# A change to a kernel

A Trainium2 kernel in raw Bass. Each change is traced through the code before it is run; then its result is given, and at the end why.

## The inputs

From the reference program:

~~~python
kernel_name = 'mk_vit_tower_d1_tok_img1024_r4_948af3'
~~~

The reference program's inputs, by name, type and shape:

~~~text
x: float32 [16, 3, 96, 96]
L0_tok_W: float32 [256, 768]
L0_tok_b: float32 [256]
L0_tok_cls_token: float32 [1, 1, 256]
L0_tok_pos_enc: float32 [1, 37, 256]
L0_attn_wq: float32 [256, 256]
L0_attn_wk: float32 [256, 256]
L0_attn_wv: float32 [256, 256]
L0_attn_wo: float32 [256, 256]
L0_ffn_gate_w: float32 [8, 256]
L0_ffn_w_gate: float32 [1024, 256]
L0_ffn_w_up: float32 [1024, 256]
L0_ffn_w_down: float32 [256, 1024]
L0_ffn_A1: float32 [8, 16, 256]
L0_ffn_B1: float32 [8, 1024, 16]
L0_ffn_A3: float32 [8, 16, 256]
L0_ffn_B3: float32 [8, 1024, 16]
L0_ffn_A2: float32 [8, 16, 1024]
L0_ffn_B2: float32 [8, 256, 16]
~~~

## The kernel

This version passes the check below. Parts that the changes do not touch are left out, as marked.

~~~python
from contextlib import ExitStack
import numpy as np
import concourse.bass as bass
from concourse import mybir
ALU = mybir.AluOpType
ACT = mybir.ActivationFunctionType
AX_X = mybir.AxisListType.X
F32 = mybir.dt.float32
F32R = mybir.dt.float32r
BF16 = mybir.dt.bfloat16
P = 128
IMAGES, CHANNELS, SIDE, PATCH = 16, 3, 96, 16
D = 256
F = 1024
EXPERTS, RANK = 8, 16
GRID = SIDE // PATCH
ROWS = GRID * GRID + 1
HALVES = 2
HALF_IMAGES = IMAGES // HALVES
GROUP_IMAGES = 3
GROUPS = -(-HALF_IMAGES // GROUP_IMAGES)
GR = GROUP_IMAGES * ROWS
GRE = GR + 1
HT = HALF_IMAGES * ROWS
HP = GROUPS * GR
HPE = HP + 1
KX = CHANNELS * PATCH * PATCH // P
KD = D // P
FT = F // P
EPS = 1e-5
SCORE_SCALE = float(D) ** -0.5
LORA_SCALE = 2.0
FAR = -1e30
LEAST = 1.1754944e-38
C_ID, C_MASK = 0, P
C_COS = C_MASK + GRE
C_SIN = C_COS + ROWS
C_ORDER = C_SIN + ROWS
C_ALL = C_ORDER + EXPERTS * EXPERTS
M_QK = 0
M_A13 = M_QK + KD * 4 * P
M_GATE = M_A13 + KD * 2 * P
M_B2 = M_GATE + KD * EXPERTS
M_ALL = M_B2 + KD * P
T_UP = 0
T_B13 = T_UP + 2 * KD * P
T_A2 = T_B13 + 2 * P
T_DOWN = T_A2 + P
T_ALL = T_DOWN + KD * P
NS = HALVES * FT
UP_PAIRS_FROM = FT + 5
WARM_UP = 8
PIECES = ((0, 1, 2, 4, KX), (0, 2, 4, KX))
EARLY_IN = (1, 2, 3)
STAGES = 5
STAGE = T_ALL
def vit_block(nc, patches, embed_w, value_w, small_w, ffn_w, const, table, out):
    ctx = ExitStack()
    with ctx:
        def sb(name, shape, dt=F32, where=ctx):
            return where.enter_context(nc.sbuf_tensor(name, shape, dt))
        def pair(name, cols, where=ctx):
            return [sb(f"{name}_{part}", [P, cols], F32R, where) for part in ("hi", "lo")]
        def sem(name):
            return ctx.enter_context(nc.semaphore(name))
        def as_f32(ap):
            return ap.bitcast(F32)
        cst = sb("cst", [P, C_ALL])
# ... lines 69 to 98 left out
        mask = [sb(f"mask{h}", [P, 2, HT]) for h in range(HALVES)]
        weight = sb("weight", [P, 2, HT])
        slot_in = sb("slot_in", [P, 2, 2, HT])
        slot_inr = pair("slot_inr", 4 * HT)
        zeros = slot_inr[0][:, 0:512]
        act_ring = sb("act_ring", [P, 2, 2, HT])
        actr = [pair(f"actr{i}", 2 * HT) for i in range(2)]
        mix_ring = sb("mix_ring", [P, 2, HT])
        mixr = [pair(f"mixr{i}", HT) for i in range(2)]
# ... lines 108 to 126 left out
        bank = [ctx.enter_context(nc.psum_tensor(f"bank{i}", [P, 512], F32)) for i in range(8)]
        def part_of(parts, a, b):
            return [p[:, a:b] for p in parts]
        def embed_load(i):
            at = [k * D for k in PIECES[0][i:i + 2]]
            return (f"w{i}", embed_w[:, at[0]:at[1]], part_of(embed, *at))
        def patch_load(h, i):
            at = [k * HP for k in PIECES[h][i:i + 2]]
            return (f"x{h}_{i}", patches[:, h, at[0]:at[1]], part_of(xhalf[h], *at))
        LOADS = [load for i in range(len(PIECES[0]) - 1) for load in (embed_load(i), patch_load(0, i))]
        LOADS += [patch_load(1, 0), patch_load(1, 1)]
        half_qk = M_A13 // 2
        LOADS += [("q_w", small_w[:, 0:half_qk], part_of(small, 0, half_qk)),
                  ("k_w", small_w[:, half_qk:M_A13], part_of(small, half_qk, M_A13)),
                  ("valout", value_w, part_of(valout, 0, 2 * KD * D)), patch_load(1, 2)]
        LOADS += [("rest_w", small_w[:, M_A13:M_ALL], part_of(small, M_A13, M_ALL))]
        LOADS += [(f"ffn{t}", ffn_w[:, t, :], part_of(ffn[t], 0, T_ALL)) for t in range(FT)]
        NAMES = [name for name, *_ in LOADS]
        EARLY = len(early_at)
        def place_of(i):
            return (i, 1) if i < EARLY else (EARLY + (i - EARLY) % STAGES, (i - EARLY) // STAGES + 1)
        places = early_at + stage
        load_at = {name: (places[place_of(i)[0]][:, 0:src.shape[1]], src, parts)
                   for i, (name, src, parts) in enumerate(LOADS)}
        loaded = [sem(f"place{i}_loaded") for i in range(len(places))]
        hi_done = sem("staged_hi_done")
        lo_done = {name: sem(f"{name}_lo_done") for name in NAMES}
        s_const, s_table = sem("const_loaded"), sem("table_loaded")
        s_rows, s_ident, s_pads, s_mhalf = sem("table_summed"), sem("ident_bf_ready"), sem("pads_cleared"), sem("minus_half_ready")
        tok_mm, tok_copied, resid_ready = sem("tok_mm"), sem("tok_copied"), sem("resid_ready")
        vo_mm, vo_hi, vo_lo = sem("vo_mm"), sem("vo_hi_ready"), sem("vo_lo_ready")
        stats_ready, moments_ready, spread_ready = sem("stats_ready"), sem("moments_ready"), sem("spread_ready")
        rstd_ready, xnorm_ready, shift_ready = sem("rstd_ready"), sem("xnorm_ready"), sem("shift_ready")
        xT_mm, xT_hi, xT_lo = sem("xT_mm"), sem("xT_hi_ready"), sem("xT_lo_ready")
        qk_mm, rot_read, rot_ready = sem("qk_mm"), sem("rot_read"), [sem("queries_rotated"), sem("keys_rotated")]
        qk_hi, queries_lo, keys_lo = sem("qk_hi_ready"), sem("queries_lo_ready"), sem("keys_lo_ready")
        v_mm, v_hi, v_lo = sem("v_mm"), sem("v_hi_ready"), sem("v_lo_ready")
        s_mm, s_masked, s_negtop = sem("scores_mm"), sem("scores_masked"), sem("neg_top_ready")
        p_ready, inv_ready = sem("probs_ready"), sem("inv_total_ready")
        pT_mm, pT_hi, pT_lo, pv_mm = sem("pT_mm"), sem("pT_hi_ready"), sem("pT_lo_ready"), sem("pv_mm")
        h2_ready = sem("h2_ready")
        gate_mm, ranks_mm, logits_ready = sem("gate_mm"), sem("ranks_mm"), sem("logits_ready")
        gap_ready, tanh_ready, slots_ready = sem("gap_ready"), sem("gap_tanh_ready"), sem("slots_ready")
        chosen_ready = sem("chosen_ready")
        ranks_ready = sem("ranks_ready")
        mask_mm, mask_ready = sem("mask_mm"), sem("mask_ready")
        weight_mm, weight_ready = sem("weight_mm"), sem("weight_ready")
        slot_in_ready, slot_hi, slot_lo = sem("slot_in_ready"), sem("slot_hi_ready"), sem("slot_lo_ready")
        mask2_ready = sem("mask2_ready")
        gate1_mm, up1_mm, gate2_mm, up2_mm = sem("gate1_mm"), sem("up1_mm"), sem("gate2_mm"), sem("up2_mm")
        silu1, silu2, act1, act2 = sem("silu1_done"), sem("silu2_done"), sem("act1_done"), sem("act2_done")
        actw, act_hi, act_lo = sem("act_weighted"), sem("act_hi_ready"), sem("act_lo_ready")
        mixed, mix_hi, mix_lo = sem("mixed"), sem("mix_hi_ready"), sem("mix_lo_ready")
        down_mm, low_mm = sem("down_mm"), sem("low_mm")
        low_masked, low_ready, low_hi, low_lo = sem("low_masked"), sem("low_ready"), sem("low_hi_ready"), sem("low_lo_ready")
        y_mm, y_act, y_dve, s_out = sem("y_mm"), sem("y_act_copied"), sem("y_dve_copied"), sem("stored")
        s_chain = sem("dve_chain")
        s_warm, s_zeros = sem("table_warm"), sem("zeros_ready")
        ident = cst[:, C_ID:C_ID + P]
        def tok_psum(h, g):
            return bank[g][0:GR, 0:D] if h == 0 else bank[4 + g // 2][0:GR, (g % 2) * D:(g % 2) * D + D]
        vo_bank = bank[1]
        def up_bank(n, w):
            return bank[4 * (n % 2) * (n == 1 or n >= UP_PAIRS_FROM) + w]
        low_bank = bank[2:4]
        def y_bank(h, m):
            return bank[(4, 6)[h] + m]
        def xT_bank(n, k):
            return bank[(0, 4, 0, 6)[n] + k]
        def rope_bank(s, parity):
            return bank[(6, 2)[s] + parity]
        def v_bank(h, g):
            return bank[(0, 6)[h] + g // 2][0:GR, (g % 2) * D:(g % 2) * D + D]
        def score_bank():
            return bank[2]
        def pT_bank():
            return bank[3]
        def rank_bank(h, w):
            return bank[(4, 6)[h] + w]
        def mask_bank(s):
            return bank[6 + s]
        def weight_bank(h, s):
            return bank[(4, 6)[h] + s]
        def logit_psum(h):
            return rank_bank(h, 1)[0:GR, HT:HT + GROUPS * EXPERTS]
        def group_rows(g):
            return min(GR, HT - g * GR)
        block = ctx.enter_context(nc.Block())
        @block.sync
        def _(sp):
            for i, name in enumerate(NAMES):
                if i >= EARLY + STAGES:
                    sp.wait_ge(hi_done, i - STAGES + 1)
                    sp.wait_ge(lo_done[NAMES[i - STAGES]], 1)
                slot, src, _parts = load_at[name]
                sp.dma_start(slot, src).then_inc(loaded[place_of(i)[0]], 16)
                if name == f"x0_{len(PIECES[0]) - 2}":
                    sp.dma_start(table_sb[:], table).then_inc(s_table, 16)
                elif name == "x1_1":
                    sp.dma_start(cst[:], const).then_inc(s_const, 16)
            for h in range(HALVES):
# ... lines 228 to 233 left out
        def _(pool):
            def inv_std(n):
                for g in range(GROUPS):
                    pool.wait_ge(spread_ready, GROUPS * n + g + 1)
                    nc.gpsimd.tensor_tensor(rstd[:, n % 2, g:g + 1], spread[:, n % 2, g:g + 1], minus_half[:, 0:1],
                                            ALU.pow).then_inc(rstd_ready, 1)
            def lo_part(name):
                pool.wait_ge(hi_done, NAMES.index(name) + 1)
                slot, _src, (hi, lo) = load_at[name]
                nc.gpsimd.tensor_tensor(lo, slot, as_f32(hi), ALU.subtract).then_inc(lo_done[name], 1)
            def embed_rows():
                pool.wait_ge(s_rows, 1)
                for g in range(GROUPS):
                    pool.wait_ge(tok_copied, g + 1)
                    nc.gpsimd.tensor_tensor(resid[1][:, g, :], resid[1][:, g, :], table_sb[:, 0, :],
                                            ALU.add).then_inc(resid_ready, 1)
            def rotated(h, s):
                pool.wait_ge(rot_read, 8 * h + 4 * (s + 1))
                nc.gpsimd.tensor_tensor(rot[s][0][:], rot[s][0][:], rot[s][1][:], ALU.subtract).then_inc(rot_ready[s], 1)
                nc.gpsimd.tensor_tensor(rot[s][2][:], rot[s][2][:], rot[s][3][:], ALU.add).then_inc(rot_ready[s], 1)
            def qk_lo_part(h, s):
                for parity in range(2):
                    pool.wait_ge(qk_hi, 4 * h + 2 * s + parity + 1)
                    at = (2 * parity + s) * HPE
                    nc.gpsimd.tensor_tensor(qk[1][:, at:at + HT], rot[s][2 * parity][:],
                                            as_f32(qk[0][:, at:at + HT]), ALU.subtract).then_inc((queries_lo, keys_lo)[s], 1)
            def second_mask(h):
                pool.wait_ge(slot_in_ready, 4 * (h + 1))
                nc.gpsimd.tensor_tensor(mask[h][:, 1, :], mask[h][:, 1, :], mask[h][:, 0, :],
                                        ALU.add).then_inc(mask2_ready, 1)
            def weigh_slot(n, slot):
                pool.wait_ge(weight_ready, 2 * (n // FT + 1))
                pool.wait_ge((act1, act2)[slot], n + 1)
                at = act_ring[:, n % 2, slot, :]
                nc.gpsimd.tensor_tensor(at, at, weight[:, slot, :], ALU.mult).then_inc(actw, 1)
            def mix(n):
                for slot in range(2):
                    weigh_slot(n, slot)
                pool.wait_ge(actw, 2 * (n + 1))
                if n >= 2:
                    pool.wait_ge(mix_hi, n - 1)
                    pool.wait_ge(mix_lo, n - 1)
                nc.gpsimd.tensor_tensor(mix_ring[:, n % 2, :], act_ring[:, n % 2, 0, :],
                                        act_ring[:, n % 2, 1, :], ALU.add).then_inc(mixed, 1)
            nc.gpsimd.memset(as_f32(zeros), 0.0).then_inc(s_zeros, 1)
            nc.gpsimd.memset(minus_half[:], -0.5).then_inc(s_mhalf, 1)
            pool.wait_ge(s_mhalf, 1)
# ... lines 281 to 287 left out
            for i in range(4):
                for part in qk:
                    last = nc.gpsimd.memset(as_f32(part[:, i * HPE + HT:(i + 1) * HPE]), 0.0)
            last.then_inc(s_pads, 1)
            lo_part("x1_2")
# ... lines 293 to 304 left out
            lo_part("ffn3")
            for n in range(NS - 1):
                mix(n)
                if n == 2:
# ... lines 309 to 313 left out
                elif n == 7:
                    second_mask(1)
                if n == NS - 2:
                    weigh_slot(n + 1, 0)
        @block.scalar
        def _(act):
            act.wait_ge(s_mhalf, 1)
            nc.scalar.activation(neg_top[:], minus_half[:], ACT.Exp).then_inc(s_warm, 1)
            def hi_part(name):
                i = NAMES.index(name)
                at, count = place_of(i)
                act.wait_ge(loaded[at], 16 * count)
                if name == f"ffn{EARLY_IN[0]}":
                    for first in NAMES[:EARLY]:
                        act.wait_ge(lo_done[first], 1)
                slot, _src, (hi, _lo) = load_at[name]
                nc.scalar.activation(hi, slot, ACT.Copy).then_inc(hi_done, 1)
            def embed_copy():
                for g in range(GROUPS):
                    act.wait_ge(tok_mm, GROUPS + max(g + 1, 2))
                    nc.scalar.activation(resid[1][:, g, :], tok_psum(1, g), ACT.Copy).then_inc(tok_copied, 1)
            def normalise(n):
                act.wait_ge(shift_ready, n // 2 + 1)
                for g in range(GROUPS):
                    nc.scalar.activation(xnorm[1][:, g, :], resid[1][:, g, :], ACT.Identity, bias=shift[:, g:g + 1],
                                         scale=rstd[:, 1, g:g + 1]).then_inc(xnorm_ready, 1)
            def xT_hi_part(n):
                act.wait_ge(xT_mm, n + 1)
                for k in range(KD):
                    nc.scalar.activation(xT[n % 2][0][:, k * HPE:k * HPE + HP], xT_bank(n, k)[:, 0:HP],
                                         ACT.Copy).then_inc(xT_hi, 1)
            def v_hi_part(h):
                act.wait_ge(v_mm, h + 1)
                if h:
                    act.wait_ge(pv_mm, GROUPS * h)
                for g in range(GROUPS):
                    nc.scalar.activation(val[0][0:GR, g * D:(g + 1) * D], v_bank(h, g), ACT.Copy).then_inc(v_hi, 1)
            def qk_hi_part(h, s):
                if h and s == 0:
                    act.wait_ge(s_mm, h)
                for parity in range(2):
                    act.wait_ge(rot_ready[s], 2 * h + parity + 1)
                    at = (2 * parity + s) * HPE
                    nc.scalar.activation(qk[0][:, at:at + HT], rot[s][2 * parity][:], ACT.Copy).then_inc(qk_hi, 1)
            def exp_scores(h):
                act.wait_ge(s_negtop, h + 1)
                if h:
                    act.wait_ge(inv_ready, h)
                for g in range(GROUPS):
                    nc.scalar.activation(scores[:, g, :], scores[:, g, :], ACT.Exp, bias=neg_top[:, g:g + 1],
                                         accum_out=total[:, g:g + 1]).then_inc(p_ready, 1)
            def pT_hi_part(h):
                act.wait_ge(pT_mm, h + 1)
                if h:
                    act.wait_ge(pv_mm, GROUPS * h)
                nc.scalar.activation(probsT[0][0:GR, :], pT_bank()[0:GR, 0:HP], ACT.Copy).then_inc(pT_hi, 1)
            def ranks_copy(h):
                act.wait_ge(ranks_mm, h + 1)
                if h:
                    act.wait_ge(slot_in_ready, 4 * h)
                for w in range(2):
                    nc.scalar.activation(ranks[:, w, :], rank_bank(h, w)[:, 0:HT], ACT.Copy).then_inc(ranks_ready, 1)
            def gap_to_tanh(h):
                act.wait_ge(gap_ready, h + 1)
                nc.scalar.activation(gap_tanh[:], gap[:], ACT.Tanh, scale=0.5).then_inc(tanh_ready, 1)
            def mask_copy(h):
                act.wait_ge(mask_mm, h + 1)
                for s in range(2):
                    nc.scalar.activation(mask[h][:, s, :], mask_bank(s)[:, 0:HT], ACT.Copy,
                                         scale=LORA_SCALE).then_inc(mask_ready, 1)
            def weight_copy(h):
                act.wait_ge(weight_mm, h + 1)
                if h:
                    act.wait_ge(actw, 2 * FT)
                for s in range(2):
                    nc.scalar.activation(weight[:, s, :], weight_bank(h, s)[:, 0:HT], ACT.Copy).then_inc(weight_ready, 1)
            def slot_hi_part(h):
                if h:
                    act.wait_ge(up2_mm, FT)
                for s in range(2):
                    for w in range(2):
                        act.wait_ge(slot_in_ready, 4 * h + 2 * s + w + 1)
                        at = slice((2 * s + w) * HT, (2 * s + w + 1) * HT)
                        nc.scalar.activation(slot_inr[0][:, at], slot_in[:, s, w, :], ACT.Copy).then_inc(slot_hi, 1)
            def silu(n, slot):
                if slot == 0:
                    act.wait_ge(gate1_mm, n + 1)
                    if n >= 2:
                        act.wait_ge(mixed, n - 1)
                        act.wait_ge(act_lo, n - 1)
                else:
                    act.wait_ge(gate2_mm, n + 1)
                nc.scalar.activation(act_ring[:, n % 2, slot, :], up_bank(n, 0)[:, 0:HT],
                                     ACT.Silu).then_inc((silu1, silu2)[slot], 1)
            def hi_parts(n):
                act.wait_ge(actw, 2 * (n + 1))
                if n >= 2:
                    act.wait_ge(down_mm, n - 1)
                nc.scalar.activation(actr[n % 2][0][:], act_ring[:, n % 2, :, :].rearrange("p s t -> p (s t)"),
                                     ACT.Copy).then_inc(act_hi, 1)
                act.wait_ge(mixed, n + 1)
                nc.scalar.activation(mixr[n % 2][0][:], mix_ring[:, n % 2, :], ACT.Copy).then_inc(mix_hi, 1)
            def low_hi_part(h):
                act.wait_ge(low_ready, h + 1)
                nc.scalar.activation(lowr[0][:], low_sum, ACT.Copy).then_inc(low_hi, 1)
            def y_copy(h):
                act.wait_ge(y_mm, KD * h + 1)
                nc.scalar.activation(yT[:, 0, :], y_bank(h, 0)[:, 0:HT], ACT.Copy).then_inc(y_act, 1)
            for name in NAMES[:NAMES.index("x1_0")]:
                hi_part(name)
            hi_part("x1_0")
            hi_part("x1_1")
            hi_part("q_w")
            hi_part("k_w")
            xT_hi_part(0)
            hi_part("valout")
            hi_part("x1_2")
            hi_part("rest_w")
            act.wait_ge(s_pads, 1)
            qk_hi_part(0, 0)
            act.wait_ge(vo_mm, 1)
            nc.scalar.activation(vo[0][:], vo_bank[:, :], ACT.Copy).then_inc(vo_hi, 1)
            qk_hi_part(0, 1)
            hi_part("ffn0")
            embed_copy()
            exp_scores(0)
            v_hi_part(0)
            pT_hi_part(0)
            normalise(1)
            hi_part("ffn1")
            xT_hi_part(1)
            hi_part("ffn2")
            hi_part("ffn3")
            xT_hi_part(2)
            hi_part("ffn4")
            qk_hi_part(1, 0)
            hi_part("ffn5")
            ranks_copy(0)
            qk_hi_part(1, 1)
            mask_copy(0)
            slot_hi_part(0)
            gap_to_tanh(0)
            hi_part("ffn6")
            exp_scores(1)
            weight_copy(0)
            for n in range(NS + 1):
                if n == FT:
                    slot_hi_part(1)
                if n < NS:
                    silu(n, 0)
                if n >= 1:
# ... lines 465 to 467 left out
                if n == 0:
                    v_hi_part(1)
                if n < NS:
                    silu(n, 1)
                if n == 0:
# ... lines 473 to 489 left out
        def _(dve):
            chain = [0]
            def link(ins):
                chain[0] += 1
                ins.then_inc(s_chain, 1)
                dve.wait_ge(s_chain, chain[0])
            def lo_part(name):
                dve.wait_ge(hi_done, NAMES.index(name) + 1)
                slot, _src, (hi, lo) = load_at[name]
                nc.vector.tensor_tensor(lo, slot, as_f32(hi), ALU.subtract).then_inc(lo_done[name], 1)
            def moments_behind(h, n, g, written):
                if 1 <= g <= GROUPS:
                    dve.wait_ge(written, GROUPS * h + g)
                    nc.vector.bn_stats(stats[:, n % 2, g - 1, :], resid[h][:, g - 1, :]).then_inc(stats_ready, 1)
                if g >= 2:
                    dve.wait_ge(stats_ready, GROUPS * n + g - 1)
                    if n >= 2:
                        dve.wait_ge(xnorm_ready, GROUPS * (n - 1))
                    nc.vector.bn_aggr(moments[:, n % 2, g - 2, :], stats[:, n % 2, g - 2, :]).then_inc(moments_ready, 1)
                    dve.wait_ge(moments_ready, GROUPS * n + g - 1)
                    nc.vector.tensor_scalar(spread[:, n % 2, g - 2:g - 1], moments[:, n % 2, g - 2, 1:2], EPS, None,
                                            ALU.add).then_inc(spread_ready, 1)
            def shift_of(n):
                dve.wait_ge(rstd_ready, GROUPS * (n + 1))
                nc.vector.scalar_tensor_tensor(out=shift[:], in0=moments[:, n % 2, :, 0], scalar=-1.0,
                                               in1=rstd[:, n % 2, :], op0=ALU.mult, op1=ALU.mult).then_inc(shift_ready, 1)
            def normalise(h, n):
                if n >= 2:
                    dve.wait_ge(xT_mm, n - 1)
                for g in range(GROUPS):
                    dve.wait_ge(rstd_ready, GROUPS * n + g + 1)
                    nc.vector.tensor_scalar(xnorm[n % 2][:, g, :], resid[h][:, g, :], moments[:, n % 2, g, 0:1],
                                            rstd[:, n % 2, g:g + 1], ALU.subtract, ALU.mult).then_inc(xnorm_ready, 1)
            def embed_rows(h):
                for g in range(GROUPS + 2):
                    if g < GROUPS and h == 0:
                        dve.wait_ge(tok_mm, g + 1)
                        nc.vector.tensor_tensor(resid[0][:, g, :], tok_psum(0, g), table_sb[:, 0, :],
                                                ALU.add).then_inc(resid_ready, 1)
                    moments_behind(h, h, g, resid_ready)
            def xT_lo_part(n):
                for k in range(KD):
                    dve.wait_ge(xT_hi, KD * n + k + 1)
                    at = slice(k * HPE, k * HPE + HP)
                    nc.vector.tensor_tensor(xT[n % 2][1][:, at], xT_bank(n, k)[:, 0:HP],
                                            as_f32(xT[n % 2][0][:, at]), ALU.subtract).then_inc(xT_lo, 1)
            def rotate(h, s, parities=(0, 1)):
                if h:
                    dve.wait_ge((queries_lo, keys_lo)[s], 2 * h)
                for i, parity, at in ((0, 0, C_COS), (2, 0, C_SIN), (1, 1, C_SIN), (3, 1, C_COS)):
                    if parity not in parities:
                        continue
                    dve.wait_ge(qk_mm, 4 * h + 2 * s + parity + 1)
                    factor = cst[:, at:at + ROWS].unsqueeze(1).to_broadcast([P, HALF_IMAGES, ROWS])
                    nc.vector.tensor_tensor(rot[s][i][:].rearrange("p (b t) -> p b t", t=ROWS),
                                            rope_bank(s, parity)[:, 0:HT].rearrange("p (b t) -> p b t", t=ROWS),
                                            factor, ALU.mult).then_inc(rot_read, 1)
            def rotated_keys(h):
                dve.wait_ge(rot_read, 8 * (h + 1))
                nc.vector.tensor_tensor(rot[1][0][:], rot[1][0][:], rot[1][1][:], ALU.subtract).then_inc(rot_ready[1], 1)
                nc.vector.tensor_tensor(rot[1][2][:], rot[1][2][:], rot[1][3][:], ALU.add).then_inc(rot_ready[1], 1)
            def keys_lo_part():
                for parity in range(2):
                    dve.wait_ge(qk_hi, 3 + parity)
                    at = (2 * parity + 1) * HPE
                    nc.vector.tensor_tensor(qk[1][:, at:at + HT], rot[1][2 * parity][:],
                                            as_f32(qk[0][:, at:at + HT]), ALU.subtract).then_inc(keys_lo, 1)
            def v_lo_part(h):
                for g in range(GROUPS):
                    dve.wait_ge(v_hi, GROUPS * h + max(g + 1, 2))
                    at = slice(g * D, (g + 1) * D)
                    nc.vector.tensor_tensor(val[1][0:GR, at], v_bank(h, g), as_f32(val[0][0:GR, at]),
                                            ALU.subtract).then_inc(v_lo, 1)
            def mask_scores(h):
                dve.wait_ge(s_mm, h + 1)
                if h:
                    dve.wait_ge(pT_mm, h)
                nc.vector.scalar_tensor_tensor(
                    out=scores[:], in0=score_bank()[0:GR, 0:GROUPS * GRE].rearrange("p (g t) -> p g t", t=GRE),
                    scalar=SCORE_SCALE, in1=cst[0:GR, C_MASK:C_MASK + GRE].unsqueeze(1).to_broadcast([GR, GROUPS, GRE]),
                    op0=ALU.mult, op1=ALU.add).then_inc(s_masked, 1)
                dve.wait_ge(s_masked, h + 1)
                dve.wait_ge(s_warm, 1)
                nc.vector.tensor_reduce(neg_top[:], scores[:], AX_X, ALU.max, negate=True).then_inc(s_negtop, 1)
            def inv_sums(h):
                dve.wait_ge(p_ready, GROUPS * (h + 1))
                if h:
                    dve.wait_ge(h2_ready, GROUPS * h)
                nc.vector.reciprocal(inv_total[:], total[:]).then_inc(inv_ready, 1)
            def pT_lo_part(h):
                dve.wait_ge(pT_hi, h + 1)
                nc.vector.tensor_tensor(probsT[1][0:GR, :], pT_bank()[0:GR, 0:HP], as_f32(probsT[0][0:GR, :]),
                                        ALU.subtract).then_inc(pT_lo, 1)
            def add_attention(h, steps=range(GROUPS + 2)):
                dve.wait_ge(inv_ready, h + 1)
                for g in steps:
                    if g < GROUPS:
                        dve.wait_ge(pv_mm, GROUPS * h + max(g + 1, 2))
                        nc.vector.scalar_tensor_tensor(out=resid[h][:, g, :], in0=v_bank(h, g),
                                                       scalar=inv_total[:, g:g + 1], in1=resid[h][:, g, :],
                                                       op0=ALU.mult, op1=ALU.add).then_inc(h2_ready, 1)
                    moments_behind(h, 2 + h, g, h2_ready)
            def choose(h):
# ... lines 593 to 598 left out
                link(nc.vector.tensor_tensor(versus[:], logits[:].unsqueeze(2).to_broadcast(all_pairs),
                                             logits[:].unsqueeze(3).to_broadcast(all_pairs), ALU.subtract))
                order = cst[0:GR, C_ORDER:C_ORDER + EXPERTS * EXPERTS]
                link(nc.vector.tensor_tensor(versus[:].rearrange("p g e j -> p g (e j)"),
                                             versus[:].rearrange("p g e j -> p g (e j)"),
                                             order.unsqueeze(1).to_broadcast([GR, GROUPS, EXPERTS * EXPERTS]), ALU.is_ge))
                link(nc.vector.tensor_reduce(place[:], versus[:], AX_X, ALU.add))
                if h:
                    dve.wait_ge(mask_mm, h)
                places = place[:].unsqueeze(3).to_broadcast([GR, GROUPS, EXPERTS, RANK])
                nc.vector.tensor_scalar(chosen_x[:, 0], places, 0.0, None, ALU.is_equal).then_inc(chosen_ready, 1)
                dve.wait_ge(chosen_ready, 2 * h + 1)
                nc.vector.scalar_tensor_tensor(out=chosen_x[:, 1], in0=places, scalar=1.0, in1=chosen_x[:, 0],
                                               op0=ALU.is_equal, op1=ALU.subtract).then_inc(chosen_ready, 1)
                link(nc.vector.scalar_tensor_tensor(out=second[:], in0=place[:], scalar=1.0, in1=logits[:],
                                                    op0=ALU.is_equal, op1=ALU.mult))
                link(nc.vector.tensor_reduce(best[:, 1, :], second[:], AX_X, ALU.add))
                if h:
                    dve.wait_ge(tanh_ready, h)
                nc.vector.tensor_tensor(gap[:], best[:, 0, :], best[:, 1, :], ALU.subtract).then_inc(gap_ready, 1)
            def weigh(h):
                dve.wait_ge(tanh_ready, h + 1)
                for s, sign in enumerate((0.5, -0.5)):
                    nc.vector.tensor_scalar(slot_w[:, s, :], gap_tanh[:], sign, 0.5, ALU.mult, ALU.add).then_inc(s_chain, 1)
                chain[0] += 2
                dve.wait_ge(s_chain, chain[0])
                if h:
                    dve.wait_ge(weight_mm, h)
                nc.vector.tensor_copy(slot_wx[:], slot_w[:].unsqueeze(3).to_broadcast([GR, 2, GROUPS, P])).then_inc(slots_ready, 1)
            def slot_inputs(h, s):
                dve.wait_ge(mask_ready, 2 * h + s + 1)
                for w in range(2):
                    dve.wait_ge(ranks_ready, 2 * h + w + 1)
                    nc.vector.tensor_tensor(slot_in[:, s, w, :], ranks[:, w, :], mask[h][:, s, :],
                                            ALU.mult).then_inc(slot_in_ready, 1)
            def slot_lo_part(h, s):
                for w in range(2):
                    dve.wait_ge(slot_hi, 4 * h + 2 * s + w + 1)
                    at = slice((2 * s + w) * HT, (2 * s + w + 1) * HT)
                    nc.vector.tensor_tensor(slot_inr[1][:, at], slot_in[:, s, w, :], as_f32(slot_inr[0][:, at]),
                                            ALU.subtract).then_inc(slot_lo, 1)
            def gated(n, slot):
                if slot == 0:
                    dve.wait_ge(silu1, n + 1)
                    dve.wait_ge(up1_mm, n + 1)
                else:
                    dve.wait_ge(silu2, n + 1)
                    dve.wait_ge(up2_mm, n + 1)
                at = act_ring[:, n % 2, slot, :]
                nc.vector.tensor_tensor(at, up_bank(n, 1)[:, 0:HT], at, ALU.mult).then_inc((act1, act2)[slot], 1)
            def lo_parts(n):
                if n >= 2:
                    dve.wait_ge(down_mm, n - 1)
                dve.wait_ge(act_hi, n + 1)
                nc.vector.tensor_tensor(actr[n % 2][1][:], act_ring[:, n % 2, :, :].rearrange("p s t -> p (s t)"),
                                        as_f32(actr[n % 2][0][:]), ALU.subtract).then_inc(act_lo, 1)
                dve.wait_ge(mix_hi, n + 1)
                nc.vector.tensor_tensor(mixr[n % 2][1][:], mix_ring[:, n % 2, :], as_f32(mixr[n % 2][0][:]),
                                        ALU.subtract).then_inc(mix_lo, 1)
            def last_mix():
                n = NS - 1
                dve.wait_ge(act2, n + 1)
                at = act_ring[:, n % 2, :, :]
                nc.vector.tensor_tensor(at[:, 1, :], at[:, 1, :], weight[:, 1, :], ALU.mult).then_inc(actw, 1)
                dve.wait_ge(actw, 2 * (n + 1))
                nc.vector.tensor_tensor(mix_ring[:, n % 2, :], at[:, 0, :], at[:, 1, :], ALU.add).then_inc(mixed, 1)
            def low_sums(h):
                dve.wait_ge(slot_lo, 4 * HALVES)
                dve.wait_ge(mask2_ready, h + 1)
                if h:
                    dve.wait_ge(s_out, 16 * KD * h)
                for s in range(2):
                    dve.wait_ge(low_mm, 2 * h + s + 1)
                    nc.vector.tensor_tensor(low[:, s, :], low_bank[s][:, 0:HT], mask[h][:, s, :],
                                            ALU.mult).then_inc(low_masked, 1)
                dve.wait_ge(low_masked, 2 * (h + 1))
                if h:
                    dve.wait_ge(low_lo, h)
                nc.vector.tensor_tensor(low_sum, low[:, 0, :], low[:, 1, :], ALU.add).then_inc(low_ready, 1)
            def low_lo_part(h):
                dve.wait_ge(low_hi, h + 1)
                nc.vector.tensor_tensor(lowr[1][:], low_sum, as_f32(lowr[0][:]), ALU.subtract).then_inc(low_lo, 1)
            def y_copy(h):
                dve.wait_ge(y_mm, KD * (h + 1))
                nc.vector.tensor_copy(yT[:, 1, :], y_bank(h, 1)[:, 0:HT]).then_inc(y_dve, 1)
            for i in range(len(PIECES[0]) - 1):
                lo_part(f"x0_{i}")
            dve.wait_ge(s_table, 16)
            nc.vector.tensor_tensor(table_sb[:, 0, :], table_sb[:, 0, :], table_sb[:, 1, :], ALU.add).then_inc(s_rows, 1)
            dve.wait_ge(s_rows, 1)
            embed_rows(0)
            normalise(0, 0)
            lo_part("x1_1")
            xT_lo_part(0)
            lo_part("valout")
            rotate(0, 0)
            rotate(0, 1)
            rotated_keys(0)
            keys_lo_part()
            dve.wait_ge(vo_hi, 1)
            nc.vector.tensor_tensor(vo[1][:], vo_bank[:, :], as_f32(vo[0][:]), ALU.subtract).then_inc(vo_lo, 1)
            lo_part("ffn0")
            mask_scores(0)
            embed_rows(1)
            v_lo_part(0)
            inv_sums(0)
            pT_lo_part(0)
            shift_of(1)
            add_attention(0, range(GROUPS))
            xT_lo_part(1)
            add_attention(0, range(GROUPS, GROUPS + 2))
            dve.wait_ge(s_const, 16)
            nc.vector.tensor_copy(ident_bf[:], ident).then_inc(s_ident, 1)
            normalise(0, 2)
# ... lines 713 to 723 left out
            lo_part("ffn5")
            for n in range(NS + 1):
                if n == FT:
                    slot_lo_part(1, 0)
                    slot_lo_part(1, 1)
                if n < NS:
                    gated(n, 0)
                if n >= 1:
                    lo_parts(n - 1)
                if n == 0:
                    v_lo_part(1)
                if n < NS:
                    gated(n, 1)
                if n == NS - 1:
                    last_mix()
                if n == 0:
# ... lines 740 to 763 left out
        def _(pe):
            def product(dst, w, x, start, stop, open_bank=False):
                nc.tensor.matmul(dst, w[0], x[0], start=start, stop=False, skip_group_check=open_bank)
                nc.tensor.matmul(dst, w[0], x[1], start=False, stop=False, skip_group_check=open_bank)
                return nc.tensor.matmul(dst, w[1], x[0], start=False, stop=stop, skip_group_check=open_bank)
            def cols(parts, a, b, rows=P):
                return [p[0:rows, a:b] for p in parts]
            def split(name):
                pe.wait_ge(hi_done, NAMES.index(name) + 1)
                pe.wait_ge(lo_done[name], 1)
# ... lines 774 to 788 left out
            def value_out():
                split("valout")
                pe.wait_ge(xT_lo, KD)
                for m in range(KD):
                    for k in range(KD):
                        last = product(vo_bank[:, m * D:(m + 1) * D], cols(valout, k * D + m * P, k * D + (m + 1) * P),
                                       cols(valout, (KD + k) * D, (KD + k + 1) * D), k == 0, k == KD - 1)
                last.then_inc(vo_mm, 1)
            def transpose_rows(n):
                pe.wait_ge(s_const, 16)
                pe.wait_ge(resid_ready, GROUPS * HALVES if n else GROUPS)
                if n == 2:
                    pe.wait_ge(h2_ready, GROUPS)
# ... lines 802 to 809 left out
            def queries_keys(h, s):
# ... lines 811 to 814 left out
                elif s == 0:
                    pe.wait_ge(rot_read, 4)
                else:
                    pe.wait_ge(s_masked, 1)
                    pe.wait_ge(pT_lo, 1)
# ... lines 820 to 825 left out
            def values(h):
                pe.wait_ge(vo_lo, 1)
                if h == 0:
                    pe.wait_ge(xT_lo, KD)
                else:
                    pe.wait_ge(mask_ready, 2)
                for g in range(GROUPS):
                    for k in range(KD):
                        at = k * HPE + g * GR
                        last = product(v_bank(h, g), cols(xT[h], at, at + GR), cols(vo, k * D, (k + 1) * D),
                                       k == 0, k == KD - 1)
                last.then_inc(v_mm, 1)
            def score(h):
# ... lines 839 to 841 left out
                if h == 0:
                    pe.wait_ge(rot_read, 8)
                else:
                    pe.wait_ge(rot_read, 16)
                for g in range(GROUPS):
# ... lines 847 to 851 left out
            def transpose_probs(h):
                pe.wait_ge(p_ready, GROUPS * (h + 1))
                for g in range(GROUPS):
                    last = nc.tensor.transpose(pT_bank()[0:GR, g * GR:(g + 1) * GR], scores[:, g, 0:GR],
                                               ident[0:GR, 0:GR])
                last.then_inc(pT_mm, 1)
            def weighted_values(h):
                pe.wait_ge(pT_lo, h + 1)
                for g in range(GROUPS):
                    pe.wait_ge(v_lo, GROUPS * h + max(g + 1, 2))
                    last = product(v_bank(h, g), cols(probsT, g * GR, (g + 1) * GR, GR),
                                   cols(val, g * D, (g + 1) * D, GR), True, True)
                    last.then_inc(pv_mm, 1)
            def router(h):
                split("rest_w")
                pe.wait_ge(xT_lo, KD * (h + 3))
                if h == 0:
                    pe.wait_ge(xT_lo, 2 * KD)
                x = xT[h]
                for g in range(GROUPS):
                    for k in range(KD):
                        at, gt = k * HPE + g * GR, M_GATE + k * EXPERTS
                        last = product(logit_psum(h)[:, g * EXPERTS:(g + 1) * EXPERTS], cols(x, at, at + GR),
                                       cols(small, gt, gt + EXPERTS), k == 0, k == KD - 1)
                last.then_inc(gate_mm, 1)
            def rank_products(h):
                x = xT[h]
                for w in range(2):
                    if w == 1:
                        pe.wait_ge(logits_ready, h + 1)
                    for k in range(KD):
                        at = M_A13 + (k * 2 + w) * P
                        last = product(rank_bank(h, w)[:, 0:HT], cols(small, at, at + P),
                                       cols(x, k * HPE, k * HPE + HT), k == 0, k == KD - 1)
                last.then_inc(ranks_mm, 1)
            def spread_masks(h):
                pe.wait_ge(chosen_ready, 2 * (h + 1))
                pe.wait_ge(s_ident, 1)
                if h == 0:
                    pe.wait_ge(rot_read, 12)
                else:
                    pe.wait_ge(ranks_ready, 2 * (h + 1))
                for s in range(2):
# ... lines 895 to 900 left out
            def spread_weights(h):
                pe.wait_ge(slots_ready, h + 1)
                if h == 0:
                    pe.wait_ge(ranks_ready, 2)
                else:
                    pe.wait_ge(mask_ready, 2 * (h + 1))
                for s in range(2):
                    for g in range(GROUPS):
                        rows = group_rows(g)
                        last = nc.tensor.transpose(weight_bank(h, s)[:, g * GR:g * GR + rows], slot_wx[0:rows, s, g, :],
                                                   ident[0:rows, 0:rows])
                last.then_inc(weight_mm, 1)
            def ffn_cols(t, at):
                return cols(ffn[t], at, at + P)
            def common(n, w):
                h, t = divmod(n, FT)
                if n == 0:
                    pe.wait_ge(xT_lo, 3 * KD)
                elif n == 1:
                    pe.wait_ge(weight_ready, 2)
                elif n == UP_PAIRS_FROM:
                    pe.wait_ge(y_act, 1)
                    pe.wait_ge(y_dve, 1)
                else:
                    pe.wait_ge((silu2, act2)[w], n if 2 < n < UP_PAIRS_FROM else n - 1)
                if h == 0 and w == 0:
                    split(f"ffn{t}")
                for k in range(KD):
                    product(up_bank(n, w)[:, 0:HT], ffn_cols(t, T_UP + (w * KD + k) * P),
                            cols(xT[h], k * HPE, k * HPE + HT), k == 0, False)
            def slot_part(n, slot, w):
                h, t = divmod(n, FT)
                if t == 0:
                    pe.wait_ge(slot_lo, 4 * h + 2 * slot + w + 1)
                if slot == 1:
                    pe.wait_ge((silu1, act1)[w], n + 1)
                x = (2 * slot + w) * HT
                product(up_bank(n, w)[:, 0:HT], ffn_cols(t, T_B13 + w * P), cols(slot_inr, x, x + HT),
                        False, True, slot == 1).then_inc(((gate1_mm, up1_mm), (gate2_mm, up2_mm))[slot][w], 1)
            def residual(h):
                if h == 0:
                    pe.wait_ge(act2, 2)
                else:
                    pe.wait_ge(weight_ready, 4)
                for m in range(KD):
                    for g in range(GROUPS):
                        rows = group_rows(g)
                        nc.tensor.matmul(y_bank(h, m)[:, g * GR:g * GR + rows], resid[h][:, g, m * P:(m + 1) * P],
                                         ident[0:GR, 0:rows], start=(g == 0), stop=False, skip_group_check=True)
            def down_ranks(n):
                h, t = divmod(n, FT)
                if t == 0:
                    if h == 0:
                        pe.wait_ge(pT_lo, 2)
                    else:
                        pe.wait_ge(low_masked, 2 * h)
                pe.wait_ge(act_lo, n + 1)
                for s in range(2):
                    last = product(low_bank[s][:, 0:HT], ffn_cols(t, T_A2), cols(actr[n % 2], s * HT, (s + 1) * HT),
                                   t == 0, t == FT - 1)
                    if t == FT - 1:
                        last.then_inc(low_mm, 1)
            def down(n):
                h, t = divmod(n, FT)
                if t == 0:
                    residual(h)
                pe.wait_ge(mix_lo, n + 1)
                for m in range(KD):
                    last = product(y_bank(h, m)[:, 0:HT], ffn_cols(t, T_DOWN + m * P),
                                   cols(mixr[n % 2], 0, HT), False, False, True)
                last.then_inc(down_mm, 1)
            def low_out(h):
                pe.wait_ge(low_lo, h + 1)
                for m in range(KD):
                    at = M_B2 + m * P
                    last = product(y_bank(h, m)[:, 0:HT], cols(small, at, at + P), cols(lowr, 0, HT), False, True, True)
                    last.then_inc(y_mm, 1)
            def keep_warm(times):
                for _ in range(times):
                    nc.tensor.matmul(bank[7][:, :], zeros[:, 0:P], zeros, start=True, stop=True)
            pe.wait_ge(s_zeros, 1)
            keep_warm(WARM_UP)
            embedding(0, range(0, 4))
            embedding(0, range(4, KX))
            embedding(1, range(0, 2))
            transpose_rows(0)
            embedding(1, range(2, 3))
            queries_keys(0, 0)
            queries_keys(0, 1)
            value_out()
            embedding(1, range(3, KX))
            score(0)
            values(0)
            transpose_probs(0)
            keep_warm(4)
            weighted_values(0)
            transpose_rows(1)
            keep_warm(6)
            queries_keys(1, 0)
            transpose_rows(2)
            queries_keys(1, 1)
            router(0)
            rank_products(0)
            pe.wait_ge(rot_read, 12)
            keep_warm(3)
            spread_masks(0)
            common(0, 0)
            common(0, 1)
# ... lines 1009 to 1013 left out
            common(1, 0)
            for n in range(NS + 2):
                if n == 0:
                    slot_part(0, 1, 0)
# ... lines 1018 to 1020 left out
                elif n == 1:
# ... lines 1022 to 1026 left out
                    slot_part(1, 1, 1)
                else:
                    if n < NS:
                        if n > 2:
                            common(n, 0)
# ... lines 1032 to 1037 left out
                    down_ranks(n - 2)
                    if n < NS:
                        slot_part(n, 1, 1)
                    down(n - 2)
# ... lines 1042 to 1052 left out
def kernel(x, L0_tok_W, L0_tok_b, L0_tok_cls_token, L0_tok_pos_enc, L0_attn_wq, L0_attn_wk, L0_attn_wv, L0_attn_wo,
# ... lines 1054 to 1059 left out
    def tiles(a):
        return a.reshape(-1, P, a.shape[1]).transpose(1, 0, 2)
    def flat(a):
        return a.reshape(P, -1)
# ... lines 1064 to 1084 left out
    pos = np.tile(np.asarray(L0_tok_pos_enc)[0], (GROUP_IMAGES, 1))
    image = np.tile(np.asarray(L0_tok_b)[None, :], (ROWS, 1))
    image[0] = np.asarray(L0_tok_cls_token)[0, 0]
    table = np.stack([pos, np.tile(image, (GROUP_IMAGES, 1))], axis=1)
# ... lines 1089 to 1102 left out
    args = [nc.dram_tensor(k, v.shape, F32, kind="ExternalInput").ap() for k, v in arrays.items()]
    out = nc.dram_tensor("out", (P, HALVES, KD, HT), F32, kind="ExternalOutput").ap()
# ... lines 1105 to 1109 left out
~~~

## The check

Each version is built for the chip and then run in the instruction-level simulator with its race detector on. The run must end, and the outputs must be finite and agree with the reference within bounds. A version can fail by a data race, a semaphore race, a deadlock, NaN or inf, wrong values, a read of memory that it has not written, or a refusal by the build. The simulator fills memory that was never written with NaN and refuses most reads of bytes that still belong to an earlier tile.

## Change 1, to the kernel above

~~~diff
--- before.py
+++ after.py
@@ -175,6 +175,7 @@
         mask2_ready = sem("mask2_ready")
         gate1_mm, up1_mm, gate2_mm, up2_mm = sem("gate1_mm"), sem("up1_mm"), sem("gate2_mm"), sem("up2_mm")
         silu1, silu2, act1, act2 = sem("silu1_done"), sem("silu2_done"), sem("act1_done"), sem("act2_done")
+        last_actw = sem("last_act_weighted")
         actw, act_hi, act_lo = sem("act_weighted"), sem("act_hi_ready"), sem("act_lo_ready")
         mixed, mix_hi, mix_lo = sem("mixed"), sem("mix_hi_ready"), sem("mix_lo_ready")
         down_mm, low_mm = sem("down_mm"), sem("low_mm")
@@ -400,17 +401,21 @@
                     act.wait_ge(gate1_mm, n + 1)
                     if n >= 2:
                         act.wait_ge(mixed, n - 1)
-                        act.wait_ge(act_lo, n - 1)
+                        act.wait_ge(act_lo, 2 * (n - 1))
                 else:
                     act.wait_ge(gate2_mm, n + 1)
                 nc.scalar.activation(act_ring[:, n % 2, slot, :], up_bank(n, 0)[:, 0:HT],
                                      ACT.Silu).then_inc((silu1, silu2)[slot], 1)
             def hi_parts(n):
-                act.wait_ge(actw, 2 * (n + 1))
                 if n >= 2:
                     act.wait_ge(down_mm, n - 1)
-                nc.scalar.activation(actr[n % 2][0][:], act_ring[:, n % 2, :, :].rearrange("p s t -> p (s t)"),
-                                     ACT.Copy).then_inc(act_hi, 1)
+                for slot in range(2):
+                    if (n, slot) == (NS - 1, 1):
+                        act.wait_ge(last_actw, 1)
+                    else:
+                        act.wait_ge(actw, 2 * n + slot + 1)
+                    nc.scalar.activation(actr[n % 2][0][:, slot * HT:(slot + 1) * HT], act_ring[:, n % 2, slot, :],
+                                         ACT.Copy).then_inc(act_hi, 1)
                 act.wait_ge(mixed, n + 1)
                 nc.scalar.activation(mixr[n % 2][0][:], mix_ring[:, n % 2, :], ACT.Copy).then_inc(mix_hi, 1)
             def low_hi_part(h):
@@ -649,9 +654,11 @@
             def lo_parts(n):
                 if n >= 2:
                     dve.wait_ge(down_mm, n - 1)
-                dve.wait_ge(act_hi, n + 1)
-                nc.vector.tensor_tensor(actr[n % 2][1][:], act_ring[:, n % 2, :, :].rearrange("p s t -> p (s t)"),
-                                        as_f32(actr[n % 2][0][:]), ALU.subtract).then_inc(act_lo, 1)
+                for slot in range(2):
+                    dve.wait_ge(act_hi, 2 * n + slot + 1)
+                    at = slice(slot * HT, (slot + 1) * HT)
+                    nc.vector.tensor_tensor(actr[n % 2][1][:, at], act_ring[:, n % 2, slot, :],
+                                            as_f32(actr[n % 2][0][:, at]), ALU.subtract).then_inc(act_lo, 1)
                 dve.wait_ge(mix_hi, n + 1)
                 nc.vector.tensor_tensor(mixr[n % 2][1][:], mix_ring[:, n % 2, :], as_f32(mixr[n % 2][0][:]),
                                         ALU.subtract).then_inc(mix_lo, 1)
@@ -659,8 +666,9 @@
                 n = NS - 1
                 dve.wait_ge(act2, n + 1)
                 at = act_ring[:, n % 2, :, :]
-                nc.vector.tensor_tensor(at[:, 1, :], at[:, 1, :], weight[:, 1, :], ALU.mult).then_inc(actw, 1)
-                dve.wait_ge(actw, 2 * (n + 1))
+                nc.vector.tensor_tensor(at[:, 1, :], at[:, 1, :], weight[:, 1, :], ALU.mult).then_inc(last_actw, 1)
+                dve.wait_ge(actw, 2 * n + 1)
+                dve.wait_ge(last_actw, 1)
                 nc.vector.tensor_tensor(mix_ring[:, n % 2, :], at[:, 0, :], at[:, 1, :], ALU.add).then_inc(mixed, 1)
             def low_sums(h):
                 dve.wait_ge(slot_lo, 4 * HALVES)
@@ -954,8 +962,8 @@
                         pe.wait_ge(pT_lo, 2)
                     else:
                         pe.wait_ge(low_masked, 2 * h)
-                pe.wait_ge(act_lo, n + 1)
                 for s in range(2):
+                    pe.wait_ge(act_lo, 2 * n + s + 1)
                     last = product(low_bank[s][:, 0:HT], ffn_cols(t, T_A2), cols(actr[n % 2], s * HT, (s + 1) * HT),
                                    t == 0, t == FT - 1)
                     if t == FT - 1:
~~~

### Trace

1. Hunks in order.
   - A new semaphore, `last_actw`.
   - `silu` waits `act_lo >= 2 * (n - 1)` in place of `n - 1`.
   - `hi_parts` becomes two ACT copies per `n`, one per slot of `act_ring[:, n % 2]`, into halves of `actr[n % 2][0]`. Each increments `act_hi`. The waits are `actw >= 2n + slot + 1`, or `last_actw` for (15, 1).
   - `lo_parts` becomes two DVE subtractions into halves of `actr[n % 2][1]`, each incrementing `act_lo`.
   - `last_mix` increments `last_actw` in place of `actw`, then waits for `actw >= 2n + 1` and `last_actw >= 1`.
   - `down_ranks` waits for `act_lo` inside the slot loop (banks 2 and 3).

2. Constants: FT = 8, NS = 16, ROWS = 37, HT = 8 * 37 = 296. The semaphores are roughly 85 named, 23 of `lo_done` (8 + 2 + 2 + 2 + 1 + 8), and 5 + EARLY places with EARLY at most 23. That is at most about 136, and one more stays below the 256 on the core, of which some are reserved.

3. Shapes and legality. `actr[i]` holds 2 * 296 = 592 columns per part. Slot 0 covers 0..296 and slot 1 covers 296..592. `act_ring[:, n % 2, slot, :]` is [P, 296], equal to each half. The ACT operands are SBUF fp32 in and float32r out, as in `slot_hi_part`. The DVE operands are both SBUF, starting at partition 0. PE reads `s * HT` to `(s + 1) * HT`, exactly the half written.

4. `actw` counts. Pool runs `mix(n)` for n = 0..14, giving slot 0 as increment 2n + 1 and slot 1 as 2n + 2, so 30. Then `weigh_slot(n + 1, 0)` at n = 14 gives 31. No printed DVE instruction increments it now.
   - n = 0: ACT waits 1, then 2.
   - n = 7: 15, then 16.
   - n = 14: 29, then 30.
   - n = 15, slot 0: 31.
   
   Can the slot 0 wait be met by the wrong producer? All 31 come from Pool. An instruction completes only when all eight cores have finished, and each core takes its share of the next instruction after its share of the present one, so the increments arrive in program order. Value 31 therefore means that slot 0 of n = 15 is weighted. Had the DVE still incremented `actw`, slot 0 could have been released by the other slot's product. `.then_inc(last_actw, 1)` shuts that out.

5. Slot 1 of n = 15. The DVE multiply writes `at[:, 1, :]` and raises `last_actw` once. Its waiters are ACT for (15, 1) and the DVE itself. The sum then reads slot 0, covered by `actw >= 31`, and slot 1, covered by `last_actw >= 1`. Both inputs are complete, so the old wait for 32 is fully replaced.
   
   Is `weight` ready for that multiply? `lo_parts(14)` on the DVE waits `act_hi >= 29`, which follows `actw >= 29`. Pool raised that after `weight_ready >= 4`. Ordered.

6. `act_hi` and `act_lo` counts. ACT makes two increments per `hi_parts`, and the DVE waits 2n + 1 and 2n + 2: (1, 2) for n = 0, (15, 16) for n = 7, (31, 32) for n = 15. Only ACT increments `act_hi`, and its queue is strict FIFO. Each DVE subtraction reads the half whose copy has completed, and reads the `act_ring` slot already weighted before that copy. `act_lo` likewise comes only from the DVE. PE waits 1 and 2, 15 and 16, 31 and 32, so both parts of half `s` are present before product `s`.

7. Does `silu(n, 0)` overwrite a slot still being read? At n = 2 it waits `mixed >= 1` and `act_lo >= 2`; value 2 is the end of both halves of `lo_parts(0)`. At n = 8: `act_lo >= 14`, the end of `lo_parts(6)`. At n = 15: 28, the end of `lo_parts(13)`. The ACT copies of those halves precede the subtractions through `act_hi`, and Pool's sum is covered by `mixed`. `silu(n, 1)` follows on the same queue behind the same waits. A count left at n - 1 would have been too low; it was doubled.

8. Reuse of `actr[n % 2]`. The hi copy and the lo subtraction both wait `down_mm >= n - 1` for n >= 2. `down(n - 2)` follows `down_ranks(n - 2)` on PE, whose matmuls complete in program order, so both halves have been read. At n = 2, `down_mm >= 1` covers n = 0; at n = 15, 14 covers n = 13. The wait stands before the slot loop in both functions, so neither half escapes it.

9. Same-time accesses made possible by the split. ACT may copy slot 0 of n while Pool multiplies slot 1 in place, or while the DVE does so at n = 15. These are disjoint columns of `act_ring`. Pool's sum only reads slot 0. PE may run slot 0's product into bank 2 while the DVE subtracts slot 1 in SBUF; no bank is shared. Bank 2's first use in each half keeps `pT_lo >= 2` or `low_masked >= 2`, ahead of the loop.

10. Cycles. `hi_parts(n)` now tests `down_mm` before `actw`, both of which it needed before. Could the earlier test block? `down(n - 2)` needs `mix_lo >= n - 1`, from `lo_parts(n - 2)`, one trip earlier on the DVE. It does not need ACT to pass `hi_parts(n)`. At the end, Pool's `weigh_slot(15, 0)` needs `act1 >= 16`, raised by `gated(15, 0)` before `last_mix`. `last_mix` needs `actw >= 31` and its own `last_actw`, not `hi_parts(15)`. The chain runs forward: Pool and DVE, then ACT, DVE and PE.

11. `mixed` increments. Pool makes 15 and the DVE the 16th. `lo_parts(14)` waits `mix_hi >= 15`, which followed `mixed >= 15`, and it stands before `last_mix`. So increment 16 comes after Pool's 15. `mix_ring[:, 1]` was last read by `hi_parts(13)` and `lo_parts(13)`, both finished behind `mix_hi` and the DVE's own wait for `act2 >= 16`, which `gated(15, 1)` raises after `lo_parts(13)`.

12. Other users. `weight_copy(1)` waits `actw >= 16`, still the end of Pool's n = 7 slot 1. The printed `residual` and `common` wait `act2`, `silu2` and y counts, which are untouched. The loop lines near the ACT, DVE and PE tails are left out; the printed lines show no other waiter on a changed count but Pool's `mix`, whose `actw >= 2 * (n + 1)` is still met by Pool's own increments.

13. Weighing: no fault was found. Values are the same elementwise copies and differences, cut into halves. The riskiest new access is ACT's read of slot 0 at n = 15 while the DVE still works on slot 1. It is closed by `act.wait_ge(actw, 2 * n + slot + 1)` = 31 with the DVE's increment moved to `last_actw`. Forecast: the check is passed.

Verdict before the run: it passes the check (chance of passing: 95 in 100).

### Result

The version passed the check.

## Why change 1 passed

A near version failed with a semaphore race:

~~~text
SemaphoreRace: Activation (I-724) waits for semaphore $200 act_weighted >= 31, which can be met by Pool (I-356) (incremented it to 31) and also by DVE (I-1262) (incremented it to 32): on hardware the wait may pass after either.
~~~

From that version to this one:

~~~diff
--- before.py
+++ after.py
@@ -176,4 +176,5 @@
         gate1_mm, up1_mm, gate2_mm, up2_mm = sem("gate1_mm"), sem("up1_mm"), sem("gate2_mm"), sem("up2_mm")
         silu1, silu2, act1, act2 = sem("silu1_done"), sem("silu2_done"), sem("act1_done"), sem("act2_done")
+        last_actw = sem("last_act_weighted")
         actw, act_hi, act_lo = sem("act_weighted"), sem("act_hi_ready"), sem("act_lo_ready")
         mixed, mix_hi, mix_lo = sem("mixed"), sem("mix_hi_ready"), sem("mix_lo_ready")
@@ -410,5 +411,8 @@
                     act.wait_ge(down_mm, n - 1)
                 for slot in range(2):
-                    act.wait_ge(actw, 2 * n + slot + 1)
+                    if (n, slot) == (NS - 1, 1):
+                        act.wait_ge(last_actw, 1)
+                    else:
+                        act.wait_ge(actw, 2 * n + slot + 1)
                     nc.scalar.activation(actr[n % 2][0][:, slot * HT:(slot + 1) * HT], act_ring[:, n % 2, slot, :],
                                          ACT.Copy).then_inc(act_hi, 1)
@@ -663,6 +667,7 @@
                 dve.wait_ge(act2, n + 1)
                 at = act_ring[:, n % 2, :, :]
-                nc.vector.tensor_tensor(at[:, 1, :], at[:, 1, :], weight[:, 1, :], ALU.mult).then_inc(actw, 1)
-                dve.wait_ge(actw, 2 * (n + 1))
+                nc.vector.tensor_tensor(at[:, 1, :], at[:, 1, :], weight[:, 1, :], ALU.mult).then_inc(last_actw, 1)
+                dve.wait_ge(actw, 2 * n + 1)
+                dve.wait_ge(last_actw, 1)
                 nc.vector.tensor_tensor(mix_ring[:, n % 2, :], at[:, 0, :], at[:, 1, :], ALU.add).then_inc(mixed, 1)
             def low_sums(h):
~~~

The weak place is slot 0 of the last trip, n = 15. Pool brings `actw` to 30 in `mix(0)` to `mix(14)` and to 31 in `weigh_slot(15, 0)`. The DVE weights slot 1 in `last_mix`, and it waits only for `act2`, not for Pool's slot 0.

In the near version that multiply also incremented `actw`. With `actw` at 30, Pool and DVE each had one increment pending, and nothing ordered the two. The new early wait `2 * n + slot + 1` = 31 could be met by either. The message says this of `act_weighted >= 31`, naming Pool and DVE. If the DVE came first, ACT could copy slot 0 before it was weighted.

Here `.then_inc(last_actw, 1)` leaves Pool as the only incrementer of `actw`, so 31 means slot 0 is done. ACT's slot 1 copy waits on `last_actw`, and the sum in `last_mix` waits for both `actw >= 31` and `last_actw >= 1`.

Before the change the shared count was safe: both waiters asked for 32, the full total, which needs both increments. The rule comes from the message: a wait must not be one that unordered increments of different engines can each meet. The split `act_hi` and `act_lo` counts have one incrementing engine each, and their waits were doubled to match.

On a chip. No chip run of this version is shown, and a pass in the simulator leaves that open.

The trace in hindsight. The forecast was right. Step 4 decided it: all 31 increments of `actw` come from Pool, and it named the failure that the near version showed. Step 10 has one slip: "from `lo_parts(n - 2)`, one trip earlier on the DVE". The DVE loop calls `lo_parts(n - 1)` in trip n, so `lo_parts(n - 2)` runs in trip n - 1, two trips before `lo_parts(n)`; the forward order still holds. Steps 10 and 12 lean partly on left-out loop lines, where the calls of `hi_parts` stand; the pass settles in the simulator that no hang appeared there.

To carry over. When a wait for a full total is split into waits for partial counts, check which engines increment that semaphore: where two do so unordered, a partial count does not tell whose work is done, and a separate semaphore for one of them restores that.
